# A change to a kernel

A Trainium2 kernel in raw Bass. Each change is traced through the code before it is run; then its result is given, and at the end why.

## The inputs

From the reference program:

~~~python
kernel_name = 'mk_sandwich_d1_jaxref_r8_0d89ff'
~~~

The reference program's inputs, by name, type and shape:

~~~text
L0_attn_x: float32 [16, 256, 128]
L0_attn_w_qkv: float32 [128, 384]
L0_attn_w_out: float32 [128, 128]
L0_attn_b_out: float32 [128]
L0_ffn_ln1_w: float32 [2, 128]
L0_ffn_ln1_b: float32 [2, 128]
L0_ffn_ln2_w: float32 [2, 128]
L0_ffn_ln2_b: float32 [2, 128]
L0_ffn_wq: float32 [2, 128, 128]
L0_ffn_wk: float32 [2, 128, 128]
L0_ffn_wv: float32 [2, 128, 128]
L0_ffn_wo: float32 [2, 128, 128]
L0_ffn_bq: float32 [2, 128]
L0_ffn_bk: float32 [2, 128]
L0_ffn_bv: float32 [2, 128]
L0_ffn_bo: float32 [2, 128]
L0_ffn_gate_w: float32 [2, 128, 8]
L0_ffn_gate_b: float32 [2, 8]
L0_ffn_e_w1: float32 [2, 8, 128, 512]
L0_ffn_e_b1: float32 [2, 8, 512]
L0_ffn_e_w2: float32 [2, 8, 512, 128]
L0_ffn_e_b2: float32 [2, 8, 128]
~~~

## The kernel

This version passes the check below. Parts that the changes do not touch are left out, as marked.

~~~python
from contextlib import ExitStack
import numpy as np
import concourse.bass as bass
from concourse import mybir
ALU = mybir.AluOpType
ACT = mybir.ActivationFunctionType
AX = mybir.AxisListType
F32 = mybir.dt.float32
BF16 = mybir.dt.bfloat16
I32 = mybir.dt.int32
U32 = mybir.dt.uint32
P = 128
H = 16
HD = P // H
HG = 4
NG = H // HG
E = 8
TOP = 2
EPS = 1e-5
SCALE = float(HD) ** -0.5
# ... lines 21 to 24 left out
ROWS = TERMS * HD
# ... lines 26 to 30 left out
def need(eng, sem, value):
    if isinstance(value, int) and value <= 0:
        return
    eng.wait_ge(sem, value)
def build(nc, x_in, w_qk, w_v, w_o, b_qk, b_v, b_o, ln1, ln2, gate_w, gate_b, e_w1, e_b1, e_w2, e_b2, out):
    B, T, D = x_in.shape
    assert D == P and T == 2 * P and B % 2 == 0 and B >= 10
    L, _, _, DFF = e_w1.shape
    FC = DFF // P
    NT = B * 2
    MAXJ = B
    JOBS = TOP * B + E
    REG = (MAXJ + 1) * T
    pe, act, dve, pool, sp = nc.tensor, nc.scalar, nc.vector, nc.gpsimd, nc.sync
    with ExitStack() as ctx:
        def sb(name, shape, dt=F32):
            return ctx.enter_context(nc.sbuf_tensor(name, shape, dt))
        def sem(name):
            return ctx.enter_context(nc.semaphore(name))
        bank = [ctx.enter_context(nc.psum_tensor(f"bank{i}", [P, 512], F32)) for i in range(8)]
        max_bank, exp_bank = bank[0:2], bank[2:4]
# ... lines 52 to 57 stand in the diff
        wqk_s = sb("wqk_s", [P, 3, 2, P])
        wv_s = sb("wv_s", [P, 3, P])
        wo_s = sb("wo_s", [P, 3, P])
        bqk_s = sb("bqk_s", [P, 3, 2])
        bv_s = sb("bv_s", [P, 3, P])
        bo_s = sb("bo_s", [P, 3, P])
        ln1_s = sb("ln1_s", [P, 3, 2])
        ln2_s = sb("ln2_s", [P, L, 2])
        gw_s = sb("gw_s", [P, L, E])
        gb_s = sb("gb_s", [P, L, E])
        w1_s = sb("w1_s", [P, E, DFF])
        w2_s = sb("w2_s", [P, E, FC, P])
        b1_s = sb("b1_s", [P, L, E, FC])
        ident = sb("ident", [P, P])
        identb = sb("identb", [P, P], BF16)
        maskneg = sb("maskneg", [P, HG, P], BF16)
        ones = sb("ones", [P, P])
        power = sb("power", [P, 2])
        iota_e = sb("iota_e", [P, E])
# ... lines 77 to 81 left out
        qkf = sb("qkf", [P, 2, T])
        rest = sb("rest", [P, 2, T])
        parts = sb("parts", [P, 2, 2, 3, T], BF16)
        stack = sb("stack", [P, 2, H, 2, T], BF16)
        vaug = sb("vaug", [P, 2, 2, H, 32])
        negm = sb("negm", [P, 2, 2, HG])
        mparts = sb("mparts", [P, 2, 2, 2, HG], BF16)
        mT = sb("mT", [2 * HG, 2, T], BF16)
        prob1 = sb("prob1", [P, 2, HG, P])
        prob0 = sb("prob0", [P, 2, HG, T])
        oT = sb("oT", [P, 2, NG, T])
        rden = sb("rden", [P, 2, H])
        on = sb("on", [P, 2, 2, P])
        onT = sb("onT", [P, 2, T])
        att = sb("att", [P, 2, 2, P])
        post_st = sb("post_st", [P, 2, 6])
        post_mv = sb("post_mv", [P, 2, 2, 2])
        post_r = sb("post_r", [P, 2, 2])
        st2 = sb("st2", [P, 2, 6])
# ... lines 101 to 106 stand in the diff
        gtmp = sb("gtmp", [P, 4, B, E])
        gsm = sb("gsm", [P, 7, B])
        hid = prob0
        chosen = sb("chosen", [P, TOP, B], I32)
        w1_job = sb("w1_job", [P, TOP, DFF])
        w2_job = sb("w2_job", [P, TOP, FC, P])
        b1_job = sb("b1_job", [P, TOP, FC])
        b2_all = sb("b2_all", [P, E, P])
        onesb = sb("onesb", [P, P], BF16)
        before = sb("before", [P, P], BF16)
        lgt = sb("lgt", [P, 2, E])
        mx = sb("mx", [P, 2, 8])
        mi = sb("mi", [P, 2, 8], U32)
        gap_all = sb("gap_all", [P, NT])
        expert_all = sb("expert_all", [P, NT, TOP])
        place_all = sb("place_all", [P, NT, TOP])
        weight_all = sb("weight_all", [P, NT, TOP])
        onehot = sb("onehot", [P, 2, TOP, E])
        either = sb("either", [P, 2, E], BF16)
# ... lines 126 to 131 left out
        earlier = sb("earlier", [P, E, E])
        tb = prob1[:, 0].rearrange("p h q -> p (h q)")
        assert max(JOBS * E, NT * TOP * E) <= HG * P
        nj, js = sb("nj", [P, E]), sb("js", [P, E])
        total = sb("total", [P, 1])
        jt = sb("jt", [P, 5, JOBS])
        job_e, job_row = sb("job_e", [P, JOBS], I32), sb("job_row", [P, JOBS], I32)
        pad_row = sb("pad_row", [P, E], I32)
        y_at_all = sb("y_at_all", [P, NT, TOP], U32)
        zeros = sb("zeros", [P, 2, P])
        xj = oT[:, 0, 0:2].rearrange("p i (t d) -> p i t d", t=2)
        xjT = oT[:, 0, 2:4]
        yj = oT[:, 1, 0:2].rearrange("p i (t d) -> p i t d", t=2)
        b2_job = oT[:, 1, 2].rearrange("p (i d) -> p i d", i=2)
        y_at = sb("y_at", [P, 2, 2, TOP], U32)
        y_got = sb("y_got", [P, 2, 2, TOP, P])
        x_routed = nc.dram_tensor("x_routed", [E * REG + T, P], F32, kind="Internal").ap()
        y_routed = nc.dram_tensor("y_routed", [JOBS * T, P], F32, kind="Internal").ap()
        const_ok, waited = sem("const_ok"), sem("waited")
        vconst_ok, qstack_ok, kstack_ok = sem("vconst_ok"), sem("qstack_ok"), sem("kstack_ok")
        x_first, x_rest = sem("x_first"), sem("x_rest")
        small_ld, later_ld = sem("small_ld"), sem("later_ld")
        expert_ld = [sem("expert_ld0"), sem("expert_ld1")]
# ... lines 155 to 160 stand in the diff
        maxT_ps, mT_sb = sem("maxT_ps"), sem("mT_sb")
        sT_ps, exp_done, sel_done, pv_ps, ot_sb = sem("sT_ps"), sem("exp_done"), sem("sel_done"), sem("pv_ps"), sem("ot_sb")
        o1_ps, attn_n, o2_ps, onT_sb, o3_ps = sem("o1_ps"), sem("attn_n"), sem("o2_ps"), sem("onT_sb"), sem("o3_ps")
        res, post_rstd = sem("res"), sem("post_rstd")
        hT_ps, hT_sb, lg_ps, lg_sb = sem("hT_ps"), sem("hT_sb"), sem("lg_ps"), sem("lg_sb")
        gate_v, gate_a, gate_p = sem("gate_v"), sem("gate_a"), sem("gate_p")
        h_ps, gelu_done, y_ps, acc = sem("h_ps"), sem("gelu_done"), sem("y_ps"), sem("acc")
        w1_got, b1_got, w2_got = sem("w1_got"), sem("b1_got"), sem("w2_got")
        top, placed, rank_ps, hk_sb = sem("top"), sem("placed"), sem("rank_ps"), sem("hk_sb")
        x_sent = [sem("x_sent0"), sem("x_sent1")]
        table, pad_dma, zeros_dma = sem("table"), sem("pad_dma"), sem("zeros_dma")
        x_got = [sem("x_got0"), sem("x_got1")]
        y_sent = [sem("y_sent0"), sem("y_sent1")]
        xjT_ps, xjT_sb, yj_sb = sem("xjT_ps"), sem("xjT_sb"), sem("yj_sb")
        fetch_at, combined = sem("fetch_at"), sem("combined")
        y_fetch = [sem("y_fetch0"), sem("y_fetch1")]
        bias_ld, bias_add = sem("bias_ld"), sem("bias_add")
        fin_v, fin_q, fin_p, fin_n, fin_x, out_dma = sem("fin_v"), sem("fin_q"), sem("fin_p"), sem("fin_n"), sem("fin_x"), sem("out_dma")
        SMALL, LATER = 5 * 16, 7 * 16
# ... lines 180 to 185 left out
        def item(step, d):
            n, par, phase, lo, hi = step
            if isinstance(n, int):
# ... lines 189 to 194 left out
        def group(step, k, lag):
            d, g = divmod(k - lag, NG)
            return item(step, d), g
        def run_steps(eng, slot, lo, hi):
            def peeled(a, b):
                for n in range(a, b):
                    for k in range(NG):
                        slot((n, n % 2, None, lo, hi), k)
            at = lo - (3 if hi == 3 * B else 2)
            for phase in range(lo // B, hi // B):
                first, last = phase * B + (6 if phase == 1 else 4), phase * B + B - (4 if phase == 2 else 2)
                peeled(at, first)
                with eng.Fori(first, last - 1, 2) as n:
                    for d in range(2):
                        for k in range(NG):
                            slot((n + d, d, phase, lo, hi), k)
                at = last
            peeled(at, hi + (6 if hi == 2 * B else 3))
        def behind(slot, step, then):
            def both(at, k):
                slot(at, k)
                n = (at[0] - step) * NG + k if isinstance(at[0], int) else -1
                if 0 <= n < len(then):
                    then[n]()
            return both
# ... lines 220 to 225 left out
        def rows_ready(i, g):
            return 32 * i.v + 16 * (g // 2 + 1)
        def pe_max(i, g, u):
            p0 = HG * g
# ... lines 230 to 234 left out
            if u == 0:
                o = bk[:].rearrange("p (h k) -> p h k", h=HG)
                nc.tensor.matmul(o, identb[:], maskneg[:], start=True, stop=False, skip_group_check=True)
                for h in range(HG):
# ... lines 239 to 249 left out
        def pe_scores(i, g, u):
            p0 = HG * g
            if u == 0:
                pe.wait_ge(row_dma[g % 2], rows_ready(i, g))
# ... lines 254 to 256 left out
            if u == 0:
                for h in range(HG):
# ... lines 259 to 266 left out
        def pe_values(i, g):
            G = 4 * i.v + g
            need(pe, v_sb, i.v + 1)
            pe.wait_ge(sel_done, 2 * G + 2)
            need(pe, ot_sb, G)
            for kb in range(2):
                for h in range(HG):
                    o = pv_bank[32 * h:32 * h + 32, kb * P:T]
                    w = vaug[:, i.par, kb, HG * g + h]
                    m = nc.tensor.matmul(o, w, (prob0, prob1)[kb][:, g % 2, h], start=kb == 0, stop=kb == 1,
                                         skip_group_check=True)
            m.then_inc(pv_ps, 1)
        def pe_max_T(i, g):
            G = 4 * i.v + g
            pe.wait_ge(negmax, 2 * G + 2)
            need(pe, mT_sb, G)
            o = mid_bank[0:2 * HG, 0:P].bitcast(BF16)
# ... lines 284 to 286 left out
            m.then_inc(maxT_ps, 1)
        def pe_xT(i):
            pe.wait_ge(xn_ok, 2 * i.v + 2)
            need(pe, qkf_sb, 4 * i.v)
            for j in range(2):
                m = nc.tensor.transpose(pre_bank[:, j * P:(j + 1) * P], xn[:, i.par, j], ident[:])
            m.then_inc(xT_ps, 1)
        def pe_qk(i):
            pe.wait_ge(xT_sb, i.v + 1)
            if i.v - 4 >= B if isinstance(i.v, int) else i.phase > 0:
# ... lines 297 to 301 left out
        def pe_v(i):
            for j in range(2):
                m = nc.tensor.matmul(v_bank[:, j * P:(j + 1) * P], xT[:, i.par, j * P:(j + 1) * P],
                                     wv_s[:, i.phase], start=True, stop=True)
            m.then_inc(v_ps, 1)
        def pe_o1(i, qb):
# ... lines 308 to 312 left out
            for g in range(NG):
                m = nc.tensor.transpose(post_bank[:, g * P:(g + 1) * P], oT[:, i.par, g, qb * P:(qb + 1) * P],
                                        ident[:])
            m.then_inc(o1_ps, 1)
        def pe_o2(i):
            pe.wait_ge(attn_n, 4 * i.v + 4)
            for qb in range(2):
                m = nc.tensor.transpose(post_bank[:, qb * P:(qb + 1) * P], on[:, i.par, qb], ident[:])
            m.then_inc(o2_ps, 1)
        def pe_o3(i):
            pe.wait_ge(onT_sb, i.v + 1)
            for qb in range(2):
                m = nc.tensor.matmul(post_bank[:, qb * P:(qb + 1) * P], onT[:, i.par, qb * P:(qb + 1) * P],
                                     wo_s[:, i.phase], start=True, stop=True)
            m.then_inc(o3_ps, 1)
        def pe_hT(i):
            pe.wait_ge(res, NRES * i.v + NRES)
            end = (2 if i.v < 2 * B else 3) * B if isinstance(i.v, int) else None
            pe.wait_ge(qkf_sb, 4 * (min(i.v + 4, end) if end else i.v + 4))
            for j in range(2):
                m = nc.tensor.transpose(pre_bank[:, T + j * P:T + (j + 1) * P], hn[:, i.par, j], ident[:])
            m.then_inc(hT_ps, 1)
        def pe_logits(i):
            pe.wait_ge(hT_sb, i.v - B + 1)
            need(pe, lg_sb, i.v - B)
            for j in range(2):
                m = nc.tensor.matmul(lg_bank[:, j * E:(j + 1) * E], hT[:, i.par, j * P:(j + 1) * P],
                                     gw_s[:, 0], start=True, stop=True)
            m.then_inc(lg_ps, 1)
        def pe_rank(i):
            u = i.v - B
            pe.wait_ge(placed, NPLACE * u + 2)
            a = either[:].rearrange("p t e -> p (t e)")
            nc.tensor.matmul(rank_bank, before[:], a, start=True, stop=False, skip_group_check=True)
            nc.tensor.matmul(rank_bank[:, E:2 * E], onesb[:], either[:, 0], start=False, stop=True,
                             skip_group_check=True)
            nc.tensor.matmul(sum_bank, onesb[:], either[:, 0], start=True, stop=False, skip_group_check=True)
            nc.tensor.matmul(sum_bank, onesb[:], either[:, 1], start=False, stop=True,
                             skip_group_check=True).then_inc(rank_ps, 1)
        def pe_slot(step, k):
            first = item(step, -4)
            cur, nxt, nxt2, old, older, oldest = (item(step, d) for d in (0, 1, 2, -1, -2, -3))
            (ie, ge), (iv, gv), (im, gm) = group(step, k, 2), group(step, k, 3), group(step, k, 1)
            if cur:
                pe_max(cur, k, 0)
            if ie:
                pe_scores(ie, ge, 0)
            if k == 0 and nxt:
                pe_qk(nxt)
            if k == 3 and old:
                if nxt:
                    pe.wait_ge(v_sb, nxt.v + 1)
                if oldest and oldest.phase == 1:
                    pe.wait_ge(lg_sb, oldest.v - B + 1)
                if first and first.phase == 1:
                    pe.wait_ge(placed, NPLACE * (first.v - B) + 4)
                pe_o1(old, 0)
            if im:
                pe_max_T(im, gm)
            if cur:
                pe_max(cur, k, 1)
            if ie:
                pe_scores(ie, ge, 1)
            if k == 0 and older:
                pe_o2(older)
            if k == 3 and older and older.phase > 0:
                pe_hT(older)
            if cur:
                pe_max(cur, k, 2)
            if ie:
                pe_scores(ie, ge, 2)
            if iv:
                pe_values(iv, gv)
            if k == 0 and older:
                pe_o3(older)
            if k == 1 and older and (nxt or oldest and oldest.phase == 1):
                pe.wait_ge(res, NRES * older.v + 1)
            if k == 1 and oldest and oldest.phase == 1:
                pe_logits(oldest)
            if k == 1 and first and first.phase == 1:
                pe_rank(first)
            if k == 1 and nxt:
                pe_v(nxt)
            if k == 3 and older and older.phase > 0 and nxt2:
                pe.wait_ge(hT_sb, older.v - B + 1)
            if k == 3 and nxt2:
                pe_xT(nxt2)
            if k == 3 and old:
                pe_o1(old, 1)
        def act_exp(i, g, u):
            act.wait_ge(sT_ps, unit(i, g, u))
            if u == 0:
                need(act, pv_ps, 4 * i.v + g - 1)
            bk = exp_bank[(g + u) % 2]
            if u == 0:
                o, s = prob1[:, g % 2].rearrange("p h q -> p (h q)"), bk[:]
            else:
                o, s = prob0[:, g % 2, 2 * u - 2:2 * u].rearrange("p h q -> p (h q)"), bk[:]
            nc.scalar.activation(o, s, ACT.Exp, scale=SCALE).then_inc(exp_done, 1)
        def act_oT(i, g):
            act.wait_ge(pv_ps, 4 * i.v + g + 1)
# ... lines 414 to 419 stand in the diff
                need(act, split, NSPLIT * (i.v - 1) + 1)
                need(act, stack_dma[i.par], stack_ready(i) - 16 * STACK_DMAS)
# ... lines 422 to 443 stand in the diff
                nc.scalar.copy(onT[:, older.par], post_bank[:, 0:T]).then_inc(onT_sb, 1)
            if k == 3 and older and older.phase > 0:
                act.wait_ge(hT_ps, older.v - B + 1)
                if older.phase == 1:
                    need(act, lg_ps, older.v - B - 1)
                    rows = hT[:, older.par]
                else:
                    rows = hT_all[:, bass.ds(older.b * T, T)]
                nc.scalar.activation(rows, pre_bank[:, T:2 * T], ACT.Identity,
                                     scale=ln2_s[:, older.phase - 1, 0:1], bias=ln2_s[:, older.phase - 1, 1:2])\
                  .then_inc(hT_sb, 1)
            if ie:
                act_exp(ie, ge, 2)
            if k == 0 and nxt:
                act_qk(nxt, 1)
            if k == 3 and nxt2:
                act.wait_ge(xT_ps, nxt2.v + 1)
                need(act, v_ps, nxt2.v - 1)
                nc.scalar.activation(xT[:, nxt2.par], pre_bank[:, 0:T], ACT.Identity,
                                     scale=ln1_s[:, nxt2.phase, 0:1], bias=ln1_s[:, nxt2.phase, 1:2])\
                  .then_inc(xT_sb, 1)
        def dve_reduce(i, g, u):
            dve.wait_ge(max_ps, unit(i, g, u))
            if u == 0:
                need(dve, negmax, 2 * (4 * i.v + g) - 2)
            bk = max_bank[(g + u) % 2]
            if u == 0:
                o, s = negm[:, g % 2, 0], bk[:].rearrange("p (h k) -> p h k", h=HG)
            else:
                o, s = negm[:, g % 2, 1, 2 * u - 2:2 * u], bk[:].rearrange("p (h k) -> p h k", h=2)
            nc.vector.tensor_reduce(o, s, AX.X, ALU.max, negate=True).then_inc(max_done, 1)
        def dve_split_max(i, g):
            G = 4 * i.v + g
            dve.wait_ge(max_done, unit(i, g, 2))
            need(dve, maxT_ps, G - 1)
            nc.vector.tensor_copy(mparts[:, g % 2, :, 0], negm[:, g % 2]).then_inc(negmax, 1)
# ... lines 480 to 489 stand in the diff
            need(dve, o2_ps, i.v - 1)
            nc.vector.reciprocal(rden[:, qb], o[:, :, HD]).then_inc(attn_n, 1)
            dve.wait_ge(attn_n, 4 * i.v + 2 * qb + 1)
            nc.vector.tensor_tensor(on[:, i.par, qb].rearrange("p (h d) -> p h d", d=HD), o[:, :, 0:HD],
                                    rden[:, qb].unsqueeze(2).to_broadcast([P, H, HD]),
                                    ALU.mult).then_inc(attn_n, 1)
        def dve_stats(src, st, s, base):
            need(dve, s, base)
            alone(dve)
            for j in range(2):
                nc.vector.bn_stats(st[:, j], src[j]).then_inc(s, 1)
        def dve_moments(st, mv, s, base):
            dve.wait_ge(s, base + 2)
            alone(dve)
            for j in range(2):
                nc.vector.bn_aggr(mv[:, j], st[:, j]).then_inc(s, 1)
        def tiles(t, i):
            return [t[:, bass.ds(2 * i.b + j, 1), :].rearrange("p a d -> p (a d)") for j in range(2)]
# ... lines 508 to 513 left out
        def dve_residual(i):
            base = NRES * i.v
            dve.wait_ge(o3_ps, i.v + 1)
            nc.vector.tensor_tensor(att[:, i.par], post_bank[:, 0:T].rearrange("p (j d) -> p j d", j=2),
                                    bo_s[:, i.phase:i.phase + 1].to_broadcast([P, 2, P]),
                                    ALU.add).then_inc(res, 1)
            if i.phase > 0:
                dve.wait_ge(res, base + 1)
                nc.vector.tensor_tensor(pair(f_all, i), pair(f_all, i), att[:, i.par], ALU.add).then_inc(res, 1)
# ... lines 523 to 525 left out
            src = tiles(f_all, i) if i.phase > 0 else [att[:, i.par, j] for j in range(2)]
            dve_stats(src, post_st, res, summed(i))
        def dve_residual_moments(i):
            need(dve, post_rstd, NRSTD * (i.v - 2) + 2)
            dve_moments(post_st, post_mv[:, i.par], res, summed(i))
        def dve_normalise(i):
            dve.wait_ge(post_rstd, NRSTD * i.v + (2 if i.phase == 0 else NRSTD))
            if i.phase > 0:
                need(dve, hT_ps, i.v - B - 1)
                if i.phase == 1:
                    need(dve, hk_sb, i.v - B - 1)
                dve_normal([hn[:, i.par, j] for j in range(2)], tiles(f_all, i), post_mv[:, i.par],
                           post_r[:, i.par], res, NRES - 7)
            else:
                att_j = [att[:, i.par, j] for j in range(2)]
                dve_normal(att_j, att_j, post_mv[:, i.par], post_r[:, i.par], res)
        def dve_x(i):
            dve.wait_ge(res, NRES * i.v + 7)
            nc.vector.tensor_tensor(pair(x_all, i), pair(x_all, i), att[:, i.par], ALU.add).then_inc(res, 1)
# ... lines 545 to 558 stand in the diff
            nc.vector.tensor_tensor(lgt[:], lg_bank.rearrange("p (j e) -> p j e", j=2),
                                    gb_s[:, 0:1].to_broadcast([P, 2, E]), ALU.add).then_inc(lg_sb, 1)
        def dve_top(i, piece):
            u = i.v - B
            at = NTOP * u
            if piece == 0:
                dve.wait_ge(lg_sb, u + 1)
                need(dve, top, at)
                alone(dve)
                for j in range(2):
                    nc.vector.max(out=mx[:, j], in_=lgt[:, j]).then_inc(top, 1)
            elif piece == 1:
                dve.wait_ge(top, at + 2)
                alone(dve)
                for j in range(2):
                    nc.vector.max_index(out=mi[:, j], in_max=mx[:, j], in_values=lgt[:, j]).then_inc(top, 1)
                gap = gap_all[:, bass.ds(2 * i.b, 2)]
                nc.vector.tensor_tensor(gap, mx[:, :, 1], mx[:, :, 0], ALU.subtract).then_inc(top, 1)
            else:
# ... lines 578 to 580 left out
        def dve_place(i, piece):
# ... lines 582 to 594 left out
            elif piece == 1:
                dve.wait_ge(placed, at + 1)
                need(dve, rank_ps, u)
                nc.vector.tensor_tensor(either[:], onehot[:, :, 0], onehot[:, :, 1], ALU.add).then_inc(placed, 1)
            elif piece == 2:
                dve.wait_ge(rank_ps, u + 1)
                nc.vector.tensor_tensor(places[:], rank_bank.rearrange("p (t e) -> p t e", t=2),
                                        counts[:].unsqueeze(1).to_broadcast([P, 2, E]), ALU.add)\
                  .then_inc(placed, 1)
                dve.wait_ge(placed, at + 3)
                nc.vector.tensor_tensor(counts[:], sum_bank, counts[:], ALU.add).then_inc(placed, 1)
# ... lines 606 to 611 left out
            elif piece == 4:
                dve.wait_ge(placed, at + 5)
                nc.vector.tensor_reduce(place, picked[:], AX.X, ALU.add).then_inc(placed, 1)
            else:
                dve.wait_ge(placed, at + 6)
                need(dve, x_sent[i.par], sent(i) - 16 * 2 * TOP)
                nc.vector.scalar_tensor_tensor(out=x_at[:, i.par], in0=expert, scalar=float(REG), in1=place,
                                               op0=ALU.mult, op1=ALU.add).then_inc(placed, 1)
        def sent(i):
            return 8 * 2 * TOP * (i.v - B + (2 if i.par == 0 else 1))
        def dve_combine(i, rank):
# ... lines 623 to 625 left out
            else:
                dve.wait_ge(combined, 4 * u + 2)
            for t, f in enumerate(tiles(f_all, i)):
                nc.vector.scalar_tensor_tensor(out=f, in0=y_got[:, i.par, t, rank],
                                               scalar=weight_all[:, bass.ds(2 * i.b + t, 1), rank], in1=f,
                                               op0=ALU.mult, op1=ALU.add).then_inc(combined, 1)
        def fetched(i):
            return 8 * 2 * TOP * (i.v - 2 * B + (2 if i.par == 0 else 1))
        def dve_mean(i):
            dve.wait_ge(hT_sb, i.v - B + 1)
            nc.vector.tensor_reduce(hmean[:, bass.ds(i.b, 1)], hT_all[:, bass.ds(i.b * T, T)], AX.X,
                                    ALU.add).then_inc(lg_sb, 1)
        def dve_input(i):
            if i.phase == 0:
                dve.wait_ge(*((x_first, 16) if isinstance(i.v, int) and i.v < 4 else (x_rest, 16)))
            elif i.phase == 1:
                dve.wait_ge(res, NRES * (i.v - B) + NRES)
            else:
                dve.wait_ge(combined, 4 * (i.v - 2 * B) + 4)
# ... lines 645 to 656 stand in the diff
                dve_mean(oldest)
            if k == 1 and older:
                dve_residual(older)
            if k == 2 and nxt2:
                dve_stats(dve_input(nxt2), pre_st, pre_stats, NPRE * nxt2.v)
            if k == 2 and older:
                dve_residual_moments(older)
            if k == 2 and placing:
                dve_place(first, 2)
            if k == 3 and older and older.phase == 0:
                dve_x(older)
            if k == 3 and nxt2:
                dve.wait_ge(pre_rstd, 2 * nxt2.v + 2)
                need(dve, xT_ps, nxt2.v - 1)
                dve_normal([xn[:, nxt2.par, j] for j in range(2)], tiles(x_all if nxt2.phase == 0 else f_all, nxt2),
                           pre_mv[:, nxt2.par], pre_r[:, nxt2.par], xn_ok)
            if k == 3 and old:
                dve_norm(old, 0)
            if k == 3 and placing:
                dve_place(first, 3)
            if cur:
                dve_reduce(cur, k, 1)
            if k == 0 and nxt2 and nxt2.phase == 2:
                dve_combine(nxt2, 0)
            if k == 0 and oldest and oldest.phase == 0:
                dve_f(oldest)
            if k == 0 and placing:
                dve_place(first, 0)
            if k == 1 and older:
                dve_residual_stats(older)
            if k == 2 and nxt2:
                need(dve, pre_rstd, 2 * (nxt2.v - 2) + 2)
# ... lines 689 to 696 stand in the diff
                dve_top(oldest, 1)
            if cur:
                dve_reduce(cur, k, 2)
                dve_split_max(cur, k)
            if k == 0 and placing:
                dve_place(first, 1)
            if k == 1 and nxt2 and nxt2.phase == 2:
                dve_combine(nxt2, 1)
            if k == 2 and older:
                dve_normalise(older)
            if k == 2 and ranked:
                dve_top(oldest, 0)
            if k == 3 and ranked:
                dve_top(oldest, 2)
            if k == 3 and placing:
                dve_place(first, 4)
            if k == 3 and placing:
                dve_place(first, 5)
            if k == 3 and older and older.phase == 0:
                need(dve, post_rstd, NRSTD * (older.v - 2) + 4)
                dve_moments(st2, mv2[:, older.par], res, NRES * older.v + 8)
        def pool_rstd(mv, r, s, base, last=1):
            alone(pool)
            nc.gpsimd.tensor_scalar(r, mv[:, :, 1], EPS, None, ALU.add).then_inc(s, 1)
            pool.wait_ge(s, base + 1)
            nc.gpsimd.tensor_tensor(r, r, power[:], ALU.pow).then_inc(s, last)
        def pool_select(i, g, u):
# ... lines 724 to 726 left out
            nc.gpsimd.affine_select(out=t, in_=t, compare_op=ALU.is_ge, fill=0.0, base=0,
                                    pattern=[[0, HG], [1, P]], channel_multiplier=-1).then_inc(sel_done, 1)
# ... lines 729 to 748 left out
        def pool_fetch(i, n):
            u = i.v - 2 * B
            t, rank = divmod(n, TOP)
            if n == 0:
                pool.wait_ge(table, NTABLE)
                if isinstance(i.v, int) and i.b < 2:
# ... lines 755 to 766 left out
        def pool_slot(step, k):
            nxt, nxt2, older, oldest, first = (item(step, d) for d in (1, 2, -2, -3, -4))
            ie, ge = group(step, k, 2)
            if k == 1 and nxt:
                pool_rest(nxt)
# ... lines 772 to 775 left out
            if k == 0 and oldest and oldest.phase == 0:
                pool.wait_ge(res, NRES * oldest.v + 12)
                pool_rstd(mv2[:, oldest.par], r2[:, oldest.par], post_rstd, NRSTD * oldest.v + 2)
            if ie:
                pool_select(ie, ge, 0)
# ... lines 781 to 784 left out
            if k == 1 and nxt:
                pool_part(nxt)
            if ie:
                pool_select(ie, ge, 1)
# ... lines 789 to 794 left out
            if k == 3 and oldest and oldest.phase == 1:
                pool.wait_ge(res, NRES * oldest.v + NRES)
                need(pool, x_sent[oldest.par], sent(oldest) - 16 * 2 * TOP)
                alone(pool)
                nc.gpsimd.tensor_copy(hk[:, oldest.par], hn[:, oldest.par]).then_inc(hk_sb, 1)
        def term_rows(t):
            first = t % SPREAD + (t // SPREAD) * SPREAD * HD
            return slice(first, first + SPREAD * (HD - 1) + 1, SPREAD)
# ... lines 803 to 812 left out
        def sp_slot(step, k):
            nxt = item(step, 1)
            im, gm = group(step, k, 1)
            if k == 2 and nxt:
                sp_stack(nxt, range(0, 2))
            if im:
                sp.wait_ge(mT_sb, 4 * im.v + gm + 1)
                alone(sp)
                need(sp, sT_ps, 12 * (im.v - 2) + 3 * gm + 3)
                alone(sp)
                sp.dma_start(stack[SHIFT:P, im.par, HG * gm:HG * (gm + 1), 0],
                             mT[:, gm % 2, :]).then_inc(row_dma[gm % 2], 16)
            if k == 2 and nxt:
                sp_stack(nxt, range(2, 6))
            if k == 3 and nxt:
                sp_stack(nxt, range(6, TERMS))
        block = ctx.enter_context(nc.Block())
        RUNS = [(0, 2 * B), (2 * B, 3 * B)]
        CHOSEN, G0 = 12, 15
        NTABLE_JOBS, NTABLE = 18, 26
        def dve_tables():
# ... lines 834 to 849 left out
            step(nc.vector.tensor_reduce(nj[:], t, AX.X, ALU.add))
            t = view([P, E, E])
            step(nc.vector.tensor_tensor(t, earlier[:], nj[:].unsqueeze(1).to_broadcast([P, E, E]), ALU.mult))
            step(nc.vector.tensor_reduce(js[:], t, AX.X, ALU.add))
            step(nc.vector.tensor_tensor(total[:], js[:, E - 1:E], nj[:, E - 1:E], ALU.add))
# ... lines 855 to 859 left out
            step(nc.vector.tensor_reduce(mask, t, AX.X, ALU.add))
# ... lines 861 to 865 left out
            step(nc.vector.scalar_tensor_tensor(out=row, in0=row, scalar=float(T), in1=spare, op0=ALU.mult,
                                                op1=ALU.add))
# ... lines 868 to 871 left out
            step(nc.vector.scalar_tensor_tensor(out=pad_row[:], in0=iota_e[:], scalar=float(REG), in1=counts[:],
                                                op0=ALU.mult, op1=ALU.add))
# ... lines 874 to 879 left out
            step(nc.vector.tensor_reduce(flat[0], t, AX.X, ALU.add))
            step(nc.vector.scalar_tensor_tensor(out=flat[2], in0=flat[0], scalar=float(T), in1=flat[1],
                                                op0=ALU.mult, op1=ALU.add))
            dve.wait_ge(gate_a, 1)
            step(nc.vector.tensor_scalar(weight_all[:, :, 0], gap_all[:], 1.0, None, ALU.add))
# ... lines 885 to 890 left out
        def dve_gate():
# ... lines 892 to 898 left out
            nc.vector.scalar_tensor_tensor(out=lg, in0=pre_bank[:, 0:B * E].rearrange("p (b e) -> p b e", e=E),
                                           scalar=1.0 / T, in1=gb_s[:, 1:2].to_broadcast([P, B, E]),
                                           op0=ALU.mult, op1=ALU.add).then_inc(gate_p, 1)
# ... lines 902 to 910 left out
            for r in range(2):
# ... lines 912 to 914 left out
                step(nc.vector.scalar_tensor_tensor(out=t, in0=t, scalar=-100.0, in1=iota, op0=ALU.mult,
                                                    op1=ALU.add))
                step(nc.vector.tensor_reduce(gsm[:, 2 + r, 0:N], t, AX.X, ALU.min))
                if r == 0:
                    step(nc.vector.tensor_tensor(oh, t, wide(2 + r), ALU.is_equal))
                    step(nc.vector.scalar_tensor_tensor(out=gtmp[:, 3, 0:N], in0=oh, scalar=-3e38, in1=lg,
                                                        op0=ALU.mult, op1=ALU.add))
                    cur = gtmp[:, 3, 0:N]
            step(nc.vector.tensor_tensor(gsm[:, 4, 0:N], gsm[:, 1, 0:N], gsm[:, 0, 0:N], ALU.subtract))
            step(nc.vector.tensor_scalar(chosen[:], gsm[:, 2:4, 0:N], 100.0, None, ALU.add))
            assert n[0] == CHOSEN
            dve.wait_ge(gate_a, 2)
            step(nc.vector.tensor_scalar(gsm[:, 6, 0:N], gsm[:, 5, 0:N], 1.0, None, ALU.add))
# ... lines 928 to 990 left out
        def ahead(j, d):
            return not isinstance(j, int) or j + d < JOBS
        def times(j, par):
            return 8 * (j + (2 if par == 0 else 1))
        def pe_jobs():
            def rows_T(j, par):
                pe.wait_ge(x_got[par], times(j, par))
                need(pe, xjT_sb, j - 1)
                for t in range(2):
                    m = nc.tensor.transpose(bank[6 + par][:, t * P:(t + 1) * P], xj[:, par, t], ident[:])
# ... lines 1001 to 1030 left out
        def entry(table, j):
            return table[0:1, j:j + 1] if isinstance(j, int) else table[0:1, bass.ds(j, 1)]
# ... lines 1033 to 1041 left out
        def dve_jobs():
            def body(j, par):
# ... lines 1044 to 1048 left out
                nc.vector.tensor_tensor(yj[:, par], bank[4 + par][:, 0:T].rearrange("p (t d) -> p t d", t=2),
                                        b2_job[:, par:par + 1].to_broadcast([P, 2, P]),
                                        ALU.add).then_inc(acc, 2)
# ... lines 1052 to 1103 left out
        def act_experts():
            def body(b):
                for r in range(TOP):
                    act_gelu(JOBS + TOP * b + r, r)
                if not isinstance(b, int) or b > 0:
# ... lines 1109 to 1135 left out
        def act_final(u):
# ... lines 1137 to 1139 left out
            for j in range(2):
                f = f_all[:, bass.ds(2 * u + j, 1), :].rearrange("p a d -> p (a d)")
                nc.scalar.activation(hn[:, 0, j], f, ACT.Identity, scale=r2[:, 0, j:j + 1],
                                     bias=r2[:, 1, j:j + 1]).then_inc(fin_n, 1)
        def dve_final_x(u):
            dve.wait_ge(fin_n, 2 * u + 2)
            x = x_all[:, bass.ds(2 * u, 2), :]
            nc.vector.tensor_tensor(x, x, hn[:, 0], ALU.add).then_inc(fin_x, 1)
        def pool_experts():
            pool.wait_ge(gate_v, CHOSEN)
            pool.wait_ge(expert_ld[1], 32 * E)
            def body(b):
                for r in range(TOP):
                    pool_w1(JOBS + TOP * b + r, r, entry(chosen[:, r], b))
                if not isinstance(b, int) or b > 1:
# ... lines 1155 to 1161 left out
        def dve_experts():
            def body(b, last):
                follow = not isinstance(b, int) or b > 0
                for r in range(TOP):
# ... lines 1166 to 1174 left out
                    nc.vector.scalar_tensor_tensor(out=pairs, in0=b2_job[:, r:r + 1].to_broadcast([P, 2, P]),
                                                   scalar=weight, in1=pairs,
                                                   op0=ALU.mult, op1=ALU.add).then_inc(bias_add, 1)
# ... lines 1178 to 1183 left out
                    for t in range(2):
                        f = f_all[:, bass.ds(2 * b + t, 1), :].rearrange("p a d -> p (a d)")
                        nc.vector.scalar_tensor_tensor(out=f, in0=bank[4 + r][:, t * P:(t + 1) * P],
                                                       scalar=weight, in1=f,
                                                       op0=ALU.mult, op1=ALU.add).then_inc(acc, 1)
# ... lines 1189 to 1207 left out
        def _(_):
# ... lines 1209 to 1215 left out
            def filled():
                sp.wait_ge(qstack_ok, 1)
                sp.wait_ge(kstack_ok, 3)
            run_steps(sp, behind(sp_slot, -1, [filled]), *RUNS[0])
            sp_jobs()
            run_steps(sp, sp_slot, *RUNS[1])
# ... lines 1222 to 1227 left out
        def _(_):
            nc.gpsimd.memset(ident[:], 0.0).then_inc(const_ok, 1)
# ... lines 1230 to 1242 left out
            nc.gpsimd.affine_select(out=ident[:], in_=ident[:], compare_op=ALU.not_equal, fill=1.0, base=0,
                                    pattern=[[-1, P]], channel_multiplier=1).then_inc(const_ok, 1)
            nc.gpsimd.affine_select(out=maskneg[:], in_=maskneg[:], compare_op=ALU.is_ge, fill=MASKED, base=0,
                                    pattern=[[0, HG], [-1, P]], channel_multiplier=1).then_inc(const_ok, 1)
            pool.wait_ge(const_ok, 11)
            nc.gpsimd.tensor_copy(identb[:], ident[:]).then_inc(const_ok, 1)
            def fill():
                nc.gpsimd.memset(stack[:, :, :, 0].bitcast(F32), 0.0).then_inc(qstack_ok, 1)
            run_steps(pool, behind(pool_slot, -1, [fill]), *RUNS[0])
            pool_jobs()
            run_steps(pool, pool_slot, *RUNS[1])
            pool_experts()
        @block.scalar
        def _(_):
            act.dma_start(bqk_s[:], b_qk).then_inc(small_ld, 16)
            act.dma_start(bv_s[:], b_v.partition_broadcast(P)).then_inc(small_ld, 16)
            for t, d in ((bo_s, b_o), (gb_s, gate_b), (b2_all, e_b2[:, 0])):
                act.dma_start(t[:], d.partition_broadcast(P)).then_inc(later_ld, 16)
            for t, d in ((wo_s, w_o), (ln2_s, ln2), (gw_s, gate_w), (b1_s, e_b1)):
                act.dma_start(t[:], d).then_inc(later_ld, 16)
            act.wait_ge(small_ld, SMALL)
            def load_experts(l):
                def piece(n):
                    e, which = divmod(n, 2)
                    if which == 0:
                        act.dma_start(w1_s[:, e], e_w1[l, e]).then_inc(expert_ld[l], 16)
                    else:
                        act.dma_start(w2_s[:, e], e_w2[l, e].rearrange("(c p) d -> p c d", p=P))\
                           .then_inc(expert_ld[l], 16)
                return [lambda n=n: piece(n) for n in range(2 * E)]
# ... lines 1273 to 1278 stand in the diff
            act.wait_ge(table, NTABLE_JOBS)
            pads(act, range(E // 2, E))
            act_jobs()
            act.wait_ge(w1_got, JOBS)
            act.wait_ge(w2_got, JOBS)
            act.dma_start(b2_all[:], e_b2[:, 1].partition_broadcast(P)).then_inc(bias_ld, 16)
            run_steps(act, behind(act_slot, 2 * B, load_experts(1)), *RUNS[1])
            act_gate()
            act_experts()
        @block.vector
        def _(_):
            def fill():
                nc.vector.memset(vaug[:], 0.0).then_inc(kstack_ok, 1)
                dve.wait_ge(kstack_ok, 1)
                nc.vector.memset(vaug[:, :, :, :, HD:HD + 1], 1.0).then_inc(kstack_ok, 1)
                nc.vector.memset(stack[:, :, :, 1].bitcast(F32), TWO_ONES).then_inc(kstack_ok, 1)
            nc.vector.memset(ones[:], 1.0).then_inc(vconst_ok, 1)
            nc.vector.memset(onesb[:], 1.0).then_inc(vconst_ok, 1)
            nc.vector.memset(zeros[:], 0.0).then_inc(vconst_ok, 1)
            nc.vector.memset(counts[:], 0.0).then_inc(vconst_ok, 1)
            dve.wait_ge(small_ld, SMALL)
            dve.wait_ge(const_ok, 12)
# ... lines 1301 to 1307 stand in the diff
            dve_gate()
            dve_experts()
        @block.tensor
        def _(_):
# ... lines 1312 to 1318 stand in the diff
            pe_experts()
def kernel(**inputs):
    import concourse.bacc as bacc
    from concourse.bass_utils import run_bass_kernel_spmd
    a = {k: np.ascontiguousarray(v) for k, v in inputs.items()}
    f = {k[7:]: v for k, v in a.items() if k.startswith("L0_ffn_")}
    x, w_qkv, w_out = a["L0_attn_x"], a["L0_attn_w_qkv"], a["L0_attn_w_out"]
    zero, one = np.zeros(P, x.dtype), np.ones(P, x.dtype)
    def by_feature(w):
        return w.reshape(-1, H, HD).transpose(0, 2, 1).reshape(w.shape)
    def rows(vectors):
        return np.stack(vectors)
    def columns(vectors):
        return np.stack(vectors, axis=-1)
    qs = [w_qkv[:, 0:P], f["wq"][0], f["wq"][1]]
    ks = [w_qkv[:, P:2 * P], f["wk"][0], f["wk"][1]]
    vs = [w_qkv[:, 2 * P:], f["wv"][0], f["wv"][1]]
    os_ = [w_out, f["wo"][0], f["wo"][1]]
    arrays = {
# ... lines 1338 to 1362 left out
~~~

## The check

Each version is built for the chip and then run in the instruction-level simulator with its race detector on. The run must end, and the outputs must be finite and agree with the reference within bounds. A version can fail by a data race, a semaphore race, a deadlock, NaN or inf, wrong values, a read of memory that it has not written, or a refusal by the build. The simulator fills memory that was never written with NaN and refuses most reads of bytes that still belong to an earlier tile.

## Change 1, to the kernel above

~~~diff
--- before.py
+++ after.py
@@ -52,6 +52,7 @@
         pv_bank, pre_bank, mid_bank, post_bank = bank[4:8]
         v_bank, lg_bank = post_bank[:, 0:T], post_bank[:, T:T + 2 * E]
         rank_bank, sum_bank = post_bank[:, T + 4 * E:T + 6 * E], post_bank[:, T + 6 * E:T + 7 * E]
+        fold_bank = [pv_bank[:, n * P:(n + 1) * P] for n in range(3)]
         x_all = sb("x_all", [P, NT, P])
         f_all = sb("f_all", [P, NT, P])
         hT_all = sb("hT_all", [P, NT * P])
@@ -101,6 +102,7 @@
         mv2 = sb("mv2", [P, 2, 2, 2])
         r2 = sb("r2", [P, 2, 2])
         hn = sb("hn", [P, 2, 2, P])
+        bvT = hn[:].rearrange("p a j d -> p (a j) d")
         hT = sb("hT", [P, 2, T])
         logits = sb("logits", [P, B, E])
         hmean = sb("hmean", [P, B])
@@ -155,6 +157,7 @@
         pre_stats, pre_rstd, xn_ok = sem("pre_stats"), sem("pre_rstd"), sem("xn_ok")
         xT_ps, xT_sb, qk_ps, v_ps = sem("xT_ps"), sem("xT_sb"), sem("qk_ps"), sem("v_ps")
         qkf_sb, split, v_sb = sem("qkf_sb"), sem("split"), sem("v_sb")
+        fold_ps, fold_sb, bo_ok = sem("fold_ps"), sem("fold_sb"), sem("bo_ok")
         stack_dma = [sem("stack_dma0"), sem("stack_dma1")]
         row_dma = [sem("row_dma0"), sem("row_dma1")]
         max_ps, max_done, negmax = sem("max_ps"), sem("max_done"), sem("negmax")
@@ -414,6 +417,10 @@
             if g == 0:
                 need(act, o1_ps, 2 * (i.v - 2) + 2)
             nc.scalar.copy(oT[:, i.par, g], pv_bank[:, 0:T]).then_inc(ot_sb, 1)
+        def act_mT(i, g):
+            act.wait_ge(maxT_ps, 4 * i.v + g + 1)
+            need(act, row_dma[g % 2], rows_ready(i, g) - 16)
+            nc.scalar.copy(mT[:, g % 2], mid_bank[0:2 * HG, 0:P].bitcast(BF16)).then_inc(mT_sb, 1)
         def act_qk(i, t):
             if t == 0:
                 act.wait_ge(qk_ps, i.v + 1)
@@ -422,22 +429,51 @@
             for o in (qkf[:, t], parts[:, i.par, t, 0]):
                 nc.scalar.activation(o, pre_bank[:, t * T:(t + 1) * T], ACT.Identity,
                                      bias=bqk_s[:, i.phase, t:t + 1]).then_inc(qkf_sb, 1)
+        def act_values(i):
+            act.wait_ge(v_ps, i.v + 1)
+            need(act, pv_ps, 4 * (i.v - 2) + 4)
+            if isinstance(i.v, int) and i.v == 0:
+                act.wait_ge(kstack_ok, 2)
+            nc.scalar.copy(vaug[:, i.par].rearrange("p j h c -> p (j h) c")[:, :, 0:HD],
+                           v_bank.rearrange("p (s d) -> p s d", d=HD)).then_inc(v_sb, 1)
+        def pe_fold_T():
+            pe.wait_ge(later_ld, LATER)
+            for n in range(3):
+                m = nc.tensor.transpose(fold_bank[n], bv_s[:, n], ident[:])
+            m.then_inc(fold_ps, 1)
+        def act_fold():
+            act.wait_ge(fold_ps, 1)
+            for n in range(3):
+                nc.scalar.copy(bvT[:, n], fold_bank[n]).then_inc(fold_sb, 1)
+        def pe_fold():
+            pe.wait_ge(fold_sb, 3)
+            for n in range(3):
+                m = nc.tensor.matmul(fold_bank[n], bvT[:, n], wo_s[:, n], start=True, stop=True)
+            m.then_inc(fold_ps, 1)
+        def dve_fold():
+            dve.wait_ge(fold_ps, 2)
+            for n in range(3):
+                nc.vector.tensor_tensor(bo_s[:, n], fold_bank[n], bo_s[:, n], ALU.add).then_inc(bo_ok, 1)
         def act_part(i):
             act.wait_ge(split, NSPLIT * i.v + 1)
             nc.scalar.copy(parts[:, i.par, :, 1], rest[:]).then_inc(split, 1)
         def act_slot(step, k):
             cur, nxt, nxt2, old, older = (item(step, d) for d in (0, 1, 2, -1, -2))
-            (ie, ge), (io, go) = group(step, k, 2), group(step, k, 4)
+            (ie, ge), (io, go), (im, gm) = group(step, k, 2), group(step, k, 4), group(step, k, 1)
             if io:
                 act_oT(io, go)
             if ie:
                 act_exp(ie, ge, 0)
+            if im:
+                act_mT(im, gm)
             if k == 0 and nxt:
                 act_qk(nxt, 0)
             if ie:
                 act_exp(ie, ge, 1)
             if k == 1 and nxt:
                 act_part(nxt)
+            if k == 2 and nxt:
+                act_values(nxt)
             if k == 0 and older:
                 act.wait_ge(o2_ps, older.v + 1)
                 need(act, o3_ps, older.v - 1)
@@ -480,10 +516,6 @@
             dve.wait_ge(negmax, 2 * G + 1)
             nc.vector.tensor_tensor(mparts[:, g % 2, :, 1], negm[:, g % 2], mparts[:, g % 2, :, 0],
                                     ALU.subtract).then_inc(negmax, 1)
-        def dve_mT(i, g):
-            dve.wait_ge(maxT_ps, 4 * i.v + g + 1)
-            need(dve, row_dma[g % 2], rows_ready(i, g) - 16)
-            nc.vector.tensor_copy(mT[:, g % 2], mid_bank[0:2 * HG, 0:P].bitcast(BF16)).then_inc(mT_sb, 1)
         def dve_norm(i, qb):
             dve.wait_ge(o1_ps, 2 * i.v + qb + 1)
             o = post_bank[:].rearrange("p (h c) -> p h c", c=32)
@@ -545,14 +577,6 @@
         def dve_f(i):
             dve.wait_ge(post_rstd, NRSTD * i.v + NRSTD)
             dve_normal(tiles(f_all, i), tiles(x_all, i), mv2[:, i.par], r2[:, i.par], res)
-        def dve_values(i):
-            dve.wait_ge(v_ps, i.v + 1)
-            need(dve, pv_ps, 4 * (i.v - 2) + 4)
-            for j in range(2):
-                m = nc.vector.tensor_tensor(vaug[:, i.par, j, :, 0:HD],
-                                            v_bank[:, j * P:(j + 1) * P].rearrange("p (h d) -> p h d", h=H),
-                                            bv_s[:, i.phase].rearrange("p (h d) -> p h d", h=H), ALU.add)
-            m.then_inc(v_sb, 1)
         def dve_logits(i):
             dve.wait_ge(lg_ps, i.v - B + 1)
             need(dve, top, NTOP * (i.v - B))
@@ -645,12 +669,9 @@
             return tiles(x_all if i.phase == 0 else f_all, i)
         def dve_slot(step, k):
             cur, nxt, nxt2, old, older, oldest, first = (item(step, d) for d in (0, 1, 2, -1, -2, -3, -4))
-            im, gm = group(step, k, 1)
             ranked, placing = oldest and oldest.phase == 1, first and first.phase == 1
             if cur:
                 dve_reduce(cur, k, 0)
-            if im:
-                dve_mT(im, gm)
             if k == 0 and older:
                 dve_norm(older, 1)
             if k == 0 and oldest and oldest.phase == 2:
@@ -689,8 +710,6 @@
                 dve_moments(pre_st, pre_mv[:, nxt2.par], pre_stats, NPRE * nxt2.v)
             if k == 2 and ranked:
                 dve_logits(oldest)
-            if k == 2 and nxt:
-                dve_values(nxt)
             if k == 3 and older and older.phase == 0:
                 dve_stats(tiles(x_all, older), st2, res, NRES * older.v + 8)
             if k == 3 and ranked:
@@ -1273,6 +1292,7 @@
             first, *others = load_experts(0)
             def loaded():
                 act.wait_ge(later_ld, LATER)
+                act_fold()
                 first()
             run_steps(act, behind(act_slot, 0, [loaded, *others]), *RUNS[0])
             act_gap()
@@ -1301,7 +1321,11 @@
             def loaded():
                 fill()
                 dve.wait_ge(later_ld, LATER)
-            run_steps(dve, behind(dve_slot, -1, [loaded]), *RUNS[0])
+            def nothing():
+                pass
+            def folded():
+                dve.wait_ge(bo_ok, 3)
+            run_steps(dve, behind(dve_slot, -1, [loaded, *[nothing] * 4, dve_fold, folded]), *RUNS[0])
             dve_tables()
             dve_jobs()
             run_steps(dve, dve_slot, *RUNS[1])
@@ -1312,7 +1336,7 @@
             pe.wait_ge(const_ok, 12)
             pe.wait_ge(vconst_ok, 4)
             pe.wait_ge(small_ld, SMALL)
-            run_steps(pe, behind(pe_slot, 0, [lambda: pe.wait_ge(later_ld, LATER)]), *RUNS[0])
+            run_steps(pe, behind(pe_slot, 0, [pe_fold_T, pe_fold, lambda: pe.wait_ge(bo_ok, 3)]), *RUNS[0])
             pe_jobs()
             run_steps(pe, pe_slot, *RUNS[1])
             pe_gate()
~~~

### Trace

1. The hunks in order.
 - `fold_bank`: three 128-column slices of `pv_bank` (bank 4).
 - `bvT`: a view of `hn`, four slots of `[P, P]`.
 - Three new semaphores: `fold_ps`, `fold_sb`, `bo_ok`.
 - `act_mT` replaces `dve_mT` (`mid_bank` to `mT`).
 - `act_values` replaces `dve_values` (`v_bank` to `vaug`, without `bv_s`).
 - `pe_fold_T`, `act_fold`, `pe_fold` and `dve_fold` add bv@wo to `bo_s`.
 - `act_slot` gains both ACT helpers, and `dve_slot` loses its two.
 - The `behind` lists of ACT, DVE and PE gain the fold steps.

2. Is the fold algebra right? `bv_s[:, n]` has one row repeated on every partition. Its transpose has feature on the partition, so `matmul(fold_bank[n], bvT[:, n], wo_s[:, n])` yields bv@wo in every row. `dve_norm` divides by the sum that the ones column HD of `vaug` supplies, so a constant added to v comes out as that constant. `on` and v both use (h d) order. `dve_residual` adds `bo_s[:, i.phase]`, for all three phases. The values agree.

3. Are the new operands legal? HD = 8. The output view `(j h) c` cut to 8 is `[P, 32, 8]`, and `v_bank` as `(s d)` is also `[P, 32, 8]`. `mid_bank[0:8, 0:128]` as BF16 is `[8, 256]`, equal to `mT[:, g % 2]`. ScalarE may read PSUM at any aligned dtype, and both outputs lie in SBUF. The three fold slices end at column 384 of 512. `dve_fold` has only one PSUM input.

4. Who writes the fold bytes first, and is bank 4 free? PE runs `pe_fold_T` after slot (0,0), `pe_fold` after (0,1), and waits `bo_ok` 3 after (0,2). The first `pe_values` has lag 3, so it runs in (0,3). `act_fold` waits `fold_ps` 1 and makes `fold_sb` 3, and `pe_fold` waits for 3. DVE's list index 5 is (0+1)*4+1, after slot (0,1), and waits `fold_ps` 2. PE touches bank 4 again only after `bo_ok` 3. Each change of owner has a wait. `bo_s` and `wo_s` come under `later_ld`, which DVE and PE have waited for. The first `dve_residual` is at n = 2, after `folded`. `hn` is rewritten only by phase 1 normalisation, after DVE has seen `fold_ps` 2.

5. Can the fold deadlock? `act_fold` follows ACT slot (0,0), whose `act_qk(1, 0)` needs `pe_qk(1)` of PE slot (0,0). PE slot (0,1) needs `negmax` from DVE slot (0,0), before `dve_fold`. ACT slot (0,1) has `act_mT(0,0)`, whose `maxT_ps` 1 comes in PE slot (0,1) before `pe_fold`; `act_fold` is already behind it. No cycle.

6. Does `act_values` deadlock at k = 2? It waits `pv_ps` for all four groups of item nxt.v-2, which is `old`. `pe_values(old, 3)` stands in PE slot k = 2 after `pe_scores(ie, ge, 2)`, while ACT has yet to issue `act_exp(ie, ge, 2)`. Score unit 2 reuses the exp bank of unit 0, already evacuated. `pe_values` needs `ot_sb` for old's group 2, made by `act_oT` at the start of ACT slot 2. PE can reach it, so the wait is met.

7. Is `vaug` initialised, and is `v_bank` safe from the next `pe_v`? For item 0, `kstack_ok` 2 covers both `vaug` memsets. `pe_v(1)` in slot (0,1) overwrites what `act_values(0)` read in slot (-1,2). `pe_qk(1)` in (0,0) waits `xT_sb` 2, which ACT increments in slot (-1,3), after `act_values(0)`. The Trainium skill on PSUM states that the ScalarE queue is strict FIFO, so PE has the order. Later, `pe_o1` waits `v_sb` nxt.v+1 explicitly.

8. Which waits left DVE with `dve_mT`? `dve_split_max` keeps its own `maxT_ps` G-1, and `act_mT` carries the `maxT_ps` and `row_dma` waits. For g = 0, v = 0 that is 16-16 = 0, and for g = 2 it is 16, the earlier DMA on the same semaphore. SP issues only after `mT_sb`. Closed.

9. What shared a bank with `dve_values`? `v_bank, lg_bank = post_bank[:, 0:T], post_bank[:, T:T + 2 * E]`, and `rank_bank`, `sum_bank` lie in `post_bank` too. All are bank 7, on all 128 partitions. At k = 2, DVE runs `dve_place(first, 2)`, which reads `rank_bank` and `sum_bank`, and `dve_logits(oldest)`, which reads `lg_bank`. Formerly `dve_values(nxt)` stood on that same queue. Now ACT reads `v_bank` in the same slot.

10. Does anything order them? Take a phase 1 step, cur.v = B+6, with oldest.v = B+3 and first.v = B+2. In slot 1 PE issues `pe_logits`, `pe_rank`, `pe_v`. `act_values` waits `v_ps` and an old `pv_ps`; neither names `lg_sb` or `placed`. The preceding `act_exp(ie, ge, 1)` implies only that PE reached `pe_scores` unit 1, after `pe_max(cur, 2, 1)`, which at two alternating banks reuses unit (1,2)'s bank. That does not require DVE's later `dve_place` piece 2 or `dve_logits`. In the other direction, `dve_logits` waits `lg_ps` and `top`; the reduces before it wait for PE's max units, which need no `v_sb`. PE asks for `v_sb`, `lg_sb` and `placed` only before `pe_o1` at k = 3. So the ACT read and both DVE reads are unordered.

11. Does a read pair matter? The Trainium skill's PSUM page says two engines on one bank and quadrant at once collide, ScalarE read with VectorE read included and at disjoint columns. PE's write of `v_bank` is ordered before the DVE reads: `dve_reduce(cur, 2, 0)` waits on a PE unit issued after `pe_v`. `dve_residual` is ordered too, by PE's `res` wait. The ACT/DVE pair alone lacks an edge.

12. Forecast: the fold, the `mT` move and the `vaug` initialisation close. The remaining fault is the bank 7 overlap in phase 1 between `act_values` and `dve_logits` or `dve_place`. It should be reported as a PSUM bank conflict; the doubt is whether a pair of reads at disjoint columns is flagged.

Verdict before the run: it fails with a data race (chance of passing: 42 in 100).

### Result

The version failed with a data race.

~~~text
PsumBankConflict: PSUM bank conflict (core 0): Activation READ(bank7) and the earlier DVE READ(bank7) both use PSUM bank 7, partitions 0-31, and nothing orders them: the earlier instruction is DVE instruction #843 and engine Activation is only synchronized with DVE instructions through #835.
Prior Instruction I-7836 : DVE TensorTensor wait:S[lg_ps]>=1 out=[dt.float32@lgt_set:[[16, 128], [1, 16]]] in=[dt.float32@bank7_set+256:[[512, 128], [1, 16]], dt.float32@gb_s_set:[[16, 128], [0, 2], [1, 8]]] op=AluOpType.add  update:S[lg_sb]++1
Current Instruction I-4669 : ACT TensorCopy wait:S[pv_ps]>=76 out=[dt.float32@vaug_set:[[2048, 128], [32, 32], [1, 8]]] in=[dt.float32@bank7_set:[[512, 128], [1, 256]]]  update:S[v_sb]++1
~~~

## Trying a fix

Step 10 found this: DVE #843, `dve_logits` waiting `lg_ps` for 1, and ACT's `act_values` waiting `pv_ps` for 76 share bank 7 unordered; ACT knows DVE only through #835. ACT needs `lg_sb` and, for step 9's `dve_place` reads, `placed`, before `act_values`.

~~~diff
--- before.py
+++ after.py
@@ -459,5 +459,5 @@
             nc.scalar.copy(parts[:, i.par, :, 1], rest[:]).then_inc(split, 1)
         def act_slot(step, k):
-            cur, nxt, nxt2, old, older = (item(step, d) for d in (0, 1, 2, -1, -2))
+            cur, nxt, nxt2, old, older, oldest, first = (item(step, d) for d in (0, 1, 2, -1, -2, -3, -4))
             (ie, ge), (io, go), (im, gm) = group(step, k, 2), group(step, k, 4), group(step, k, 1)
             if io:
@@ -474,4 +474,8 @@
                 act_part(nxt)
             if k == 2 and nxt:
+                if oldest and oldest.phase == 1:
+                    act.wait_ge(lg_sb, oldest.v - B + 1)
+                if first and first.phase == 1:
+                    act.wait_ge(placed, NPLACE * (first.v - B) + 4)
                 act_values(nxt)
             if k == 0 and older:
~~~

Both waits put the DVE reads before the ACT read; PE's `v_sb` wait before `pe_o1` orders later increments of `lg_sb` and `placed` behind them. A cycle is the new risk: `dve_logits` needs `pe_max(cur, 2, 1)`, whose ACT inputs precede `act_values`, so none appears. PE already uses both counts. A fault in the second run or left-out code could still show, but a pass is likely. Chance of passing: 86 in 100.

The patched version passed the check.

The run confirms that the two waits order the DVE reads before ACT's read; the patched version was not run on a chip. The patch cures the fault and keeps the change whole, giving up the overlap of `act_values`, and ACT work behind it, with those reads in phase 1. Neither wait was tested alone. The try's claim that ACT needs `placed` is too strong: in DVE slot 2 `dve_place(first, 2)` stands before `dve_logits(oldest)`, and where `first` is in phase 1 `oldest` is too, so by DVE queue order the `lg_sb` wait should already cover those reads. DVE waits on `v_sb` before its reads would be another place, not tried.

## Why change 1 failed

The deciding rule is the PSUM skill page's: two different engines on one bank and quadrant need an order, reads and disjoint columns included. Before the change `dve_values` and `dve_logits` stood on one DVE queue, which supplied it.

A run on the chip can go wrong: the page reports a collision error and wrong data when such reads overlap. Whether they overlap in time here is not run.

The trace in hindsight. The cause was reached as well as the kind of failure: steps 9 and 10 decided it, step 11 supplied the rule. Two statements are too wide, without changing the verdict. Step 10 says that PE asks for `v_sb`, `lg_sb` and `placed` only before `pe_o1`: `pe_values`, `pe_logits` and `pe_rank` wait on them too, but for earlier items or earlier pieces, so none of those waits orders this pair. Step 4 says that only phase 1 normalisation rewrites `hn`: phase 2 normalisation and `act_final` write it as well, later still. Step 10 left one bound out: the `pv_ps` wait also passes through `pe_scores` unit 2, behind `pe_max(cur, 2, 2)`, so it likely covers `dve_reduce(cur, 2, 0)`; `dve_logits` comes later, so the conclusion holds. The left-out lines of `pe_max` matter there. The result settles step 12's doubt: a pair of reads at disjoint columns is flagged. The reported `dve_logits` is for the first item of phase 1, and `pv_ps` 76 makes the `act_values` that of item 20, so B = 16 and first.v = 15, in phase 0, and `dve_place` was not yet running. No run reported its pair with `act_values`; the patched version's `placed` wait orders that pair too.

To carry over. When a PSUM access moves to another engine, list every read and write that other engines make in that bank on the same 32-partition quadrants, whatever the columns, and find what orders each with the moved access; the old shared queue may have been the only order.
